# A change to a kernel

A Trainium2 kernel in raw Bass. Each change is traced through the code before it is run; then its result is given, and at the end why.

## The inputs

From the reference program:

~~~python
kernel_name = 'mk_adj_resnorm_d2_adj_r2_09e47f'
~~~

The reference program's inputs, by name, type and shape:

~~~text
x: float32 [8192, 64]
adj: float32 [8192, 8192]
L0_gnn_t: float32 [1]
L1_gnn_W_gat: float32 [64, 64]
L1_gnn_a_gat: float32 [128, 1]
L1_gnn_w_ih_e: float32 [192, 128]
L1_gnn_w_hh_e: float32 [192, 64]
L1_gnn_b_ih_e: float32 [192]
L1_gnn_b_hh_e: float32 [192]
L1_gnn_w_ih_n: float32 [192, 64]
L1_gnn_w_hh_n: float32 [192, 64]
L1_gnn_b_ih_n: float32 [192]
L1_gnn_b_hh_n: float32 [192]
~~~

## The kernel

This version passes the check below. Parts that the changes do not touch are left out, as marked.

~~~python
from contextlib import ExitStack
import concourse.bass as bass
from concourse import mybir
P = 128
Q = 32
G = P // Q
BANK = 512
D = 64
EPS = 1e-5
ALPHA = 0.2
NEG_INF = -9000000000000000.0
F_CONST, B_CONST, R_CONST = 1.0, 0.1, 0.01
# ... lines 13 to 23 left out
    def __init__(self, eng, sem, base=0):
        self.eng, self.sem, self.base, self.n = eng, sem, base, 0
# ... lines 26 to 29 left out
def build_gnn(nc, x, adj, w_gat, a_gat, w_ih_e, w_hh_e, b_ih_e, b_hh_e, w_ih_n, w_hh_n, b_ih_n, b_hh_n, out):
    N = adj.shape[0]
    GQ = N // G
    C = GQ // Q
    NB = N // P
    assert N % 8192 == 0 and x.shape[1] == D
    STRIP = 4 * BANK
    SPT = N // STRIP
    RING = 8
    TPB = RING // SPT
    LNG = 8
    GROUPS = C // LNG
    GC = C // 2
    XG = C // 4
    K = N // BANK
    UC = 16
    SLOTS = 4
    HC = 4
    RH = BANK // Q // 2
    U = 2 * (C // UC)
    MS = 4
    H = 2 * U
    RB = BANK // Q
    scratch = nc.dram_tensor("h_rows", (N, D), F32, kind="Internal").ap()
    stack = ExitStack()
    def sem(name):
        return stack.enter_context(nc.semaphore(name))
    def keep(name, shape, dt):
        return stack.enter_context(nc.sbuf_tensor(name, shape, dt))
    with stack:
        hk = keep("hk", [P, C, D], F32)
        parts = keep("parts", [P, C, 2, D], F32R)
        ring = keep("ring", [P, RING, STRIP], F32)
# ... lines 63 to 65 left out
        ps = stack.enter_context(nc.psum_tensor("ps", [P, 8, BANK], F32))
# ... lines 67 to 92 left out
        nat = keep("nat", [P, 4, D], F32)
        stage = keep("stage", [P, 4, D], F32)
# ... lines 95 to 102 left out
        xn = final[:, :, :].rearrange("p a m -> p (a m)").rearrange("p (c d) -> p c d", d=D)
        x2 = mask[:, :, :, :].rearrange("p s c i -> p (s c i)")
        slot_view = [at[:, i, :, :].rearrange("p c i -> p (c i)") for i in range(4)]
        pair = parts[:, C - 4:C, :, :].rearrange("p c e d -> p (c e d)").rearrange("p (t e m) -> p t e m", t=2, e=2)
# ... lines 107 to 110 left out
        sq = slot_view[3][:, 0:LNG * D].rearrange("p (c d) -> p c d", d=D)
# ... lines 112 to 115 left out
        wsum = [final[:, 2, :], at[:, 2, 1, :]]
        y = final[:, 7, 0:4 * D].rearrange("p (b d) -> p b d", d=D)
        yo = final[:, 7, 4 * D:8 * D].rearrange("p (b d) -> p b d", d=D)
        prob = [prob0, at[:, 2, 2, 0:4 * D].rearrange("p (b d) -> p b d", d=D)]
        ysq = hn[:, 0:4 * D].rearrange("p (b d) -> p b d", d=D)
        cnt = [tr, tz]
# ... lines 122 to 129 stand in the diff
        s_dsign = sem("diagonal_signs")
        s_raw = {prefix: [sem(f"{prefix}unit_loaded{i}") for i in range(SLOTS)] for prefix in ("f_", "g_")}
        s_miss, s_missed, s_flag = sem("misses_by_row"), sem("misses"), sem("flag_made")
        b = dict(locals())
        one_pass(nc, b)
def one_pass(nc, b):
    flag = b["flag"]
    first = First(nc, b)
    fast = Fast(nc, b, first)
    full = Full(nc, b)
    with nc.Block() as block:
        @block.sync
# ... lines 142 to 157 left out
            nc.tensor.matmul(b["ps"][0:1, HN, 0:b["K"]], b["one"][:, :], b["seen_k"][:, :], start=True,
                             stop=True).then_inc(b["s_missed"], 1)
# ... lines 160 to 185 left out
def load_unit(eng, b, prefix, k, v, groups=(0, 1, 2, 3)):
    RH, UC, GQ, slot = b["RH"], b["UC"], b["GQ"], v % b["SLOTS"]
    wide, rows = v // 2, v % 2
    raw = unit_view(b, slot).rearrange("p (f m) -> p f m", f=RH)
    for g in groups:
        eng.dma_start(
            raw[Q * g:Q * g + Q, :, :],
            b["adj"][bass.ds(k * BANK + rows * (RH * Q), RH * Q),
                     GQ * g + UC * Q * wide:GQ * g + UC * Q * (wide + 1)].rearrange(
                "(f ii) m -> ii f m", ii=Q)).then_inc(b["s_raw"][prefix][slot], 16)
def freed(v):
    return 4 * (v // 2) + v % 2 - 5
def unit_view(b, slot):
    return b["ring"][:, 2 * slot:2 * slot + 2, :].rearrange("p r m -> p (r m)")
def pair_view(t, pair):
    at = 2 * (pair % 2)
# ... lines 202 to 217 stand in the diff
    dve.wait_ge(fast.s["mask_ready"], K * b["H"])
    dve.wait_ge(b["s_counts"], 4)
    nc.vector.tensor_reduce(b["seen_k"][:, :], b["seen"][:, :].rearrange("p (k h) -> p k h", k=K), AX,
                            ALU.add).then_inc(s_miss, 1)
    nc.vector.tensor_reduce(b["count_k"][:, :], b["count"][:, :].rearrange("p (k e) -> p k e", k=K), AX,
                            ALU.add).then_inc(s_miss, 1)
    dve.wait_ge(s_miss, 2)
    nc.vector.tensor_tensor(out=b["seen_k"][:, :], in0=b["seen_k"][:, :], in1=b["count_k"][:, :],
                            op=ALU.subtract).then_inc(s_miss, 1)
    dve.wait_ge(b["s_missed"], 1)
    nc.vector.tensor_scalar(b["miss"][:, 0:K], b["ps"][0:1, HN, 0:K], 0.0, None, ALU.not_equal).then_inc(s_miss, 1)
    dve.wait_ge(s_miss, 4)
    nc.vector.tensor_reduce(b["miss"][:, K:K + 1], b["miss"][:, 0:K], AX, ALU.max).then_inc(s_miss, 1)
    dve.wait_ge(s_miss, 5)
    nc.vector.tensor_copy(b["flag"][:, :], b["miss"][:, K:K + 1]).then_inc(b["s_flag"], 1)
    dve.wait_ge(b["s_flag"], 1)
class First:
# ... lines 235 to 241 left out
        self.s = {n: b["sem"](n) for n in self.SEMS.split()}
        self.s_x = [b["sem"](f"x_loaded{i}") for i in range(4)]
        self.s_strip = [b["sem"](f"strip_loaded{i}") for i in range(b["RING"])]
        self.UNITS = b["LNG"] * b["SPT"]
    def load_x(self, eng, part):
        b = self.b
        cs = slice(part * b["C"] // 4, (part + 1) * b["C"] // 4)
        eng.dma_start(b["xn"][:, cs, :], b["x"].rearrange("(c p) d -> p c d", p=P)[:, cs, :]).then_inc(self.s_x[part], 16)
    def sync(self, sp):
        nc, b, s = self.nc, self.b, self.s
        N, STRIP, SPT, RING, TPB, C, adj = (b[n] for n in "N STRIP SPT RING TPB C adj".split())
# ... lines 253 to 255 left out
            sp.dma_start(b["ring"][:, slot, :], adj[bass.ds(P * tile, P), STRIP * strip:STRIP * (strip + 1)]
                         ).then_inc(self.s_strip[slot], 16)
        for part in range(4):
            sp.wait_ge(self.s_x[part], 16)
        for slot in range(RING):
            load(slot // SPT, slot % SPT, slot)
        with nc.allow_non_contiguous_dma(reason="the diagonal, once"):
            sp.dma_start(b["dnat"][:, :], adj.rearrange("i j -> (i j)")[0:N * N:N + 1].rearrange(
                "(b p) -> p b", p=P)).then_inc(s["diagonal_loaded"], 16)
        with sp.Fori(1, C // TPB) as body:
            for slot in range(RING):
                sp.wait_ge(s["gram_free"], 2 + (body - 1) * RING + slot + 1)
                carry(sp, b["s_carry"])
                sp.wait_ge(s["signs_summed"], (body - 1) * RING + slot + 1)
                carry(sp, b["s_carry"])
                load(body * TPB + slot // SPT, slot % SPT, slot)
# ... lines 272 to 278 stand in the diff
        pool.dma_start(wstage[0:D, 0, :], b["w_gat"]).then_inc(s_w, 16)
        for dup in range(2):
            for m in range(2):
                pool.dma_start(wstage[0:D, 2 + 6 * m + dup:2 + 6 * m + 6:2, :],
                               b["w_ih_e"].rearrange(gate_view, t=3)[:, :, D * m:D * m + D]).then_inc(s_w, 16)
# ... lines 284 to 292 left out
    def gpsimd(self, pool):
        nc, b, s = self.nc, self.b, self.s
        ident, pick, two, power, keep_x, sq, lsum = (b[n] for n in "ident pick two power keep_x sq lsum".split())
        LNG, XG, GC, GROUPS = b["LNG"], b["XG"], b["GC"], b["GROUPS"]
# ... lines 297 to 313 left out
        for half in range(2):
# ... lines 315 to 320 left out
        with pool.Fori(0, GROUPS - 1) as grp:
# ... lines 322 to 330 left out
            chain.after(nc.gpsimd.tensor_tensor(out=hg, in0=sq, in1=lsum[:, 1, :].unsqueeze(2).to_broadcast(wide),
                                                op=ALU.subtract))
            carry(pool, b["s_carry"])
            nc.gpsimd.tensor_tensor(out=sq, in0=hg, in1=hg, op=ALU.mult).then_inc(s["squares_ready"], 1)
            pool.wait_ge(s["variance_ready"], grp + 1)
            chain.after(nc.gpsimd.tensor_tensor(out=lsum[:, 3, :], in0=lsum[:, 2, :], in1=power[:, 0:LNG],
                                                op=ALU.pow))
# ... lines 338 to 354 stand in the diff
        pool.wait_ge(b["s_dsign"], 1)
        pool.wait_ge(s["signs_counted"], b["GROUPS"])
        nc.gpsimd.tensor_tensor(out=count[:, :], in0=count[:, :], in1=b["dsign"][:, :],
                                op=ALU.subtract).then_inc(s_counts, 1)
        pool.wait_ge(s_counts, 1)
# ... lines 360 to 363 left out
    def scalar(self, act):
        nc, b, s, ps = self.nc, self.b, self.s, self.b["ps"]
        x2, pair, signs, ring, rowsign = (b[n] for n in "x2 pair signs ring rowsign".split())
        LNG, SPT, RING, GROUPS, XG = (b[n] for n in "LNG SPT RING GROUPS XG".split())
        for part in range(2, 4):
            self.load_x(act, part)
        for q in range(XG):
            act.wait_ge(s["xt_transposed"], q + 1)
            nc.scalar.copy(x2[:, BANK * q:BANK * (q + 1)], ps[:, q % 4, :]).then_inc(s["high_ready"], 1)
        def make_pair(tile):
# ... lines 374 to 376 left out
            lo, hi = slice(0, D), slice(D, P)
# ... lines 378 to 388 left out
        nc.scalar.copy(wie[:, :, :, :].rearrange("p m t d -> p (m t d)"), ps[:, 5, 0:6 * D]).then_inc(kept, 1)
        nc.scalar.copy(whh[:, :, :].rearrange("p t (e d) -> p (t e) d", e=2),
                       ps[0:D, 6, 0:6 * D].rearrange("p (t d) -> p t d", d=D)).then_inc(kept, 1)
        nc.scalar.copy(wihn[:, :, :], ps[0:D, 4, D:4 * D].rearrange("p (t d) -> p t d", d=D)).then_inc(kept, 1)
        act.wait_ge(s["weight_products"], 1)
        nc.scalar.copy(va[:, 0, :], ps[:, 7, 0:2]).then_inc(kept, 1)
        nc.scalar.copy(va[:, 1, 0:1], ps[:, 7, 1:2]).then_inc(kept, 1)
        nc.scalar.copy(va[:, 1, 1:2], ps[:, 7, 0:1]).then_inc(kept, 1)
        nc.scalar.copy(w2[D:P, :, :], ps[D:P, 7, D:4 * D].rearrange("p (t d) -> p t d", d=D)).then_inc(kept, 1)
        act.wait_ge(kept, 9)
        nc.scalar.copy(w_edge[0:D, :, :], wie[0:D, 0, 0:2, :]).then_inc(kept, 1)
        nc.scalar.copy(w_edge[D:P, :, :], whh[:, 0:2, 0:D]).then_inc(kept, 1)
        nc.scalar.copy(w_node[0:D, :, :], whh[:, 0:2, D:2 * D]).then_inc(kept, 1)
        nc.scalar.copy(w_node[D:P, :, :], w2[D:P, 0:2, :]).then_inc(kept, 1)
        row_signs = rowsign.rearrange("p c s -> p (c s)")
        for unit in range(GROUPS * self.UNITS):
            grp, i = divmod(unit, self.UNITS)
            act.wait_ge(self.s_strip[unit % RING], (unit // RING + 1) * 16)
            if unit >= 2:
                act.wait_ge(s["signs_summed"], unit - 1)
            nc.scalar.activation(signs[:, unit % 2, :], ring[:, unit % RING, :], ACT.Sign,
                                 accum_out=row_signs[:, unit:unit + 1]).then_inc(s["signs_summed"], 1)
            tile = unit // SPT + 1
# ... lines 412 to 428 stand in the diff
        XG, SPT, TPB, RING, STRIP, C = (b[n] for n in "XG SPT TPB RING STRIP C".split())
        pe.wait_ge(s["ident_made"], 2)
        for q in range(XG):
            if q % (XG // 4) == 0:
                pe.wait_ge(self.s_x[q // (XG // 4)], 16)
            if q >= 4:
                pe.wait_ge(s["low_ready"], q - 3)
            for i in range(4):
                for half in range(2):
                    last = nc.tensor.matmul(ps[D * half:D * half + D, q % 4, P * i:P * i + P],
                                            xn[:, 4 * q + i, :], ident[:], start=True, stop=True,
                                            skip_group_check=True)
            last.then_inc(s["xt_transposed"], 1)
# ... lines 442 to 449 left out
        for o in range(6):
            last = nc.tensor.transpose(ps[0:D, 6, D * o:D * o + D], wstage[0:D, 14 + o, :], id64)
# ... lines 452 to 458 left out
        with pe.Fori(0, C // TPB) as body:
            for t in range(TPB):
                pe.wait_ge(s["pair_ready"], (body * TPB + t) * 3 + 3)
                for strip in range(SPT):
# ... lines 463 to 466 left out
                    for e in range(2):
                        for i in range(4):
                            cols = slice(STRIP * strip + BANK * i, STRIP * strip + BANK * (i + 1))
                            last = nc.tensor.matmul(ps[:, 4 * (n % 2) + i, :], pair[:, t % 2, e, :], x2[:, cols],
                                                    start=e == 0, stop=e == 1)
                    last.then_inc(s["gram_ready"], 1)
    def vector(self, dve):
        nc, b, s, ps = self.nc, self.b, self.s, self.b["ps"]
        x2, ring, bias, brz, bhn = (b[n] for n in "x2 ring bias brz bhn".split())
        RING, GROUPS, XG, C = b["RING"], b["GROUPS"], b["XG"], b["C"]
        hi = slice(D, P)
        dve.sem_inc(s["gram_free"], 2)
# ... lines 479 to 492 left out
        AT = {1: self.shift, 5: self.mean, 9: self.variance}
        def group(grp, first):
            chain = None if first else Chain(dve, s["vector_chain"], (grp - 1) * 3)
            for i in range(self.UNITS):
                if not first and i in AT:
                    AT[i](dve, grp - 1, chain)
                unit = grp * self.UNITS + i
# ... lines 500 to 530 left out
    def variance(self, dve, grp, chain):
# ... lines 532 to 539 left out
    def last_mean(self, dve):
        nc, b, chain = self.nc, self.b, self.chain
        hg, wide = self.last_group()
        lsum, sq, grp = b["lsum"], b["sq"], b["GROUPS"] - 1
# ... lines 544 to 549 left out
    def last_variance(self, dve):
        nc, b, chain = self.nc, self.b, self.chain
        hg, wide = self.last_group()
        lsum, sq, grp = b["lsum"], b["sq"], b["GROUPS"] - 1
        chain.after(nc.vector.tensor_tensor(out=hg, in0=sq, in1=lsum[:, 1, :].unsqueeze(2).to_broadcast(wide),
                                            op=ALU.subtract))
        chain.after(nc.vector.tensor_tensor(out=sq, in0=hg, in1=hg, op=ALU.mult))
# ... lines 557 to 561 left out
    def last_rows(self, dve):
# ... lines 563 to 568 left out
    def second_low(self, dve):
        nc, b = self.nc, self.b
        for q in (2, 3):
            cs = slice(q * b["C"] // 4, (q + 1) * b["C"] // 4)
            dve.wait_ge(b["s_hi"][1], q - 1)
            nc.vector.tensor_tensor(out=b["parts"][:, cs, 1, :], in0=b["hk"][:, cs, :],
                                    in1=b["parts"][:, cs, 0, :].bitcast(F32), op=ALU.subtract).then_inc(b["s_lo"][1], 1)
def make_not_diag(nc, pool, b):
    shift = b["U"] // 2
    nc.gpsimd.memset(b["not_diag"][:], 1.0).then_inc(b["s_nd"], 1)
    for g in range(G):
        pool.wait_ge(b["s_nd"], g + 1)
        nd = b["not_diag"][Q * g:Q * g + Q, g * shift + shift - 1, :]
        nc.gpsimd.affine_select(out=nd, in_=nd, compare_op=ALU.not_equal, fill=0.0, base=0,
                                pattern=[[-1, Q]], channel_multiplier=1).then_inc(b["s_nd"], 1)
    pool.wait_ge(b["s_nd"], G + 1)
def no_diagonal(nc, pool, b, prefix, k, u):
    U, UC, RH, SLOTS = b["U"], b["UC"], b["RH"], b["SLOTS"]
    start = (u % 2) * RH * Q
    raw = unit_view(b, u % SLOTS)[:, start:start + Q]
    diag = bass.AP(tensor=raw.tensor, offset=raw.offset, ap=[list(raw.ap[0]), [UC * Q + Q, RH], [1, Q]])
    pool.wait_ge(b["s_raw"][prefix][u % SLOTS], (k * (U // SLOTS) + u // SLOTS + 1) * (16 * G))
    carry(pool, b["s_carry"])
    return nc.gpsimd.tensor_tensor(
        out=diag, in0=diag,
        in1=b["not_diag"][:, bass.ds(k + (U // 2 - 1 - u // 2), 1), :].to_broadcast([P, RH, Q]), op=ALU.mult)
ACC_T, ACC_S, ACC_C = 0, 1, 2
# ... lines 596 to 641 stand in the diff
        H, HC, RH = self.H, b["HC"], b["RH"]
        lo, hi = slice(0, D), slice(D, P)
        sums, wsum, lows, co, ls, y = b["sums"][0], b["wsum"][0], b["lows"], b["co"], b["ls"], b["y"]
        hT, tr, tz, hn, nn = b["hT"], b["tr"], b["tz"], b["hn"], b["nn"]
        wide = [P, 4, D]
        CHAIN = 19
        def of(table, k):
            return b[table][:, bass.ds(k * 4, 4)]
        def turn(k, half, first):
            n = k * H + half
            pair, rows = half // 2, half % 2
            v = 2 * (pair // 2) + rows
            if pair % 2 == 0:
                dve.wait_ge(s["diagonal_out"], k * self.U + v + 1)
            if not (first and half < 4):
                dve.wait_ge(s["weighed_done"], n - rows - 2)
                dve.wait_ge(s["mask_ready"], n - rows - 2)
            raw = unit_view(b, v % b["SLOTS"]).rearrange("p (f c q) -> p f c q", f=RH, q=Q)
            to = pair_view(b["at"], pair)[:, :, RH * Q * rows:RH * Q * (rows + 1)]
            nc.vector.transpose(
# ... lines 662 to 669 stand in the diff
            nc.vector.tensor_tensor(out=sums[lo, :], in0=ps[lo, ACC_S, :], in1=lows[lo, :],
                                    op=ALU.add).then_inc(s["summed"], 1)
        def softmax(k, c):
            a, top = co[:, 0, :, 0], co[:, 2, :, 0]
            dve.wait_ge(s["by_row_ready"], k + 1)
# ... lines 675 to 679 left out
            c.after(nc.vector.tensor_tensor(out=co[:, 3, :, 0], in0=a, in1=top, op=ALU.subtract))
            nc.vector.tensor_scalar(co[:, 3, :, 1], top, -1.0, NEG_INF, ALU.mult, ALU.add).then_inc(s["logits_ready"], 1)
        def probabilities(k, c):
# ... lines 683 to 691 left out
        def scale(k, c):
            dve.wait_ge(s["probabilities_spread"], k + 1)
            dve.wait_ge(s["weighed_summed"], k + 1)
            nc.vector.tensor_tensor(out=wsum[hi, :], in0=ps[hi, IN, :], in1=wsum[hi, :],
                                    op=ALU.mult).then_inc(s["scaled"], 1)
        def reset(k, c):
            dve.wait_ge(s["tanh_r_ready"], k + 1)
            dve.wait_ge(s["h_part_ready"], k + 1)
            dve.wait_ge(s["gates"], k * 3 + 2)
            c.after(nc.vector.scalar_tensor_tensor(out=hn, in0=tr, scalar=1.0, in1=hn, op0=ALU.add, op1=ALU.mult))
            nc.vector.tensor_tensor(out=hn, in0=ps[:, IN, :], in1=hn, op=ALU.add).then_inc(s["new_input_ready"], 1)
        def update(k, c):
            dve.wait_ge(s["new_ready"], k + 1)
            dve.wait_ge(s["ht_ready"], (k + 1) * 3)
            dve.wait_ge(s["tanh_z_ready"], k + 1)
            c.after(nc.vector.tensor_tensor(out=hT, in0=hT, in1=nn, op=ALU.subtract))
            c.after(nc.vector.scalar_tensor_tensor(out=tz, in0=tz, scalar=1.0, in1=hT, op0=ALU.add, op1=ALU.mult))
            nc.vector.scalar_tensor_tensor(out=hT, in0=tz, scalar=0.5, in1=nn, op0=ALU.mult,
                                           op1=ALU.add).then_inc(s["state_ready"], 1)
        def residual(k, c):
            dve.wait_ge(s["turned_back"], k + 1)
# ... lines 713 to 721 stand in the diff
            c.after(nc.vector.tensor_tensor(out=y, in0=y, in1=ls[:, 1, :].unsqueeze(2).to_broadcast(wide),
                                            op=ALU.subtract))
        def variance(k, c):
# ... lines 725 to 763 stand in the diff
            if not (first and half < MS):
                act.wait_ge(s["added_done"], n - half % 2 - 2)
            cols = slice(RH * Q * (half % 2), RH * Q * (half % 2 + 1))
            nc.scalar.activation(
                pair_view(b["mask"], half // 2)[:, :, cols], pair_view(b["at"], half // 2)[:, :, cols].bitcast(U32),
                ACT.Sign, accum_out=b["seen"][:, bass.ds(n, 1)]).then_inc(s["mask_ready"], 1)
# ... lines 770 to 787 stand in the diff
        def exps(k):
            act.wait_ge(s["logits_ready"], k + 1)
            nc.scalar.activation(b["co"][:, 4, :, 0:2], b["co"][:, 3, :, 0:2], ACT.Exp).then_inc(s["exps_ready"], 1)
        def state_in(k):
            act.wait_ge(s["ht_turned"], k + 1)
            nc.scalar.copy(b["hT"], ps[:, MISC, :]).then_inc(s["ht_ready"], 1)
            nc.scalar.copy(b["sums"][0][hi, :], ps[hi, MISC, :]).then_inc(s["ht_ready"], 1)
            nc.scalar.copy(b["wsum"][0][lo, :], ps[lo, MISC, :]).then_inc(s["ht_ready"], 1)
        def gates(k):
            act.wait_ge(s["gates"], k * 3 + 1)
            nc.scalar.activation(b["tr"], ps[:, R, :], ACT.Tanh, bias=b["brz"][:, 0:1],
                                 scale=0.5).then_inc(s["tanh_r_ready"], 1)
            nc.scalar.activation(b["hn"], ps[:, HN, :], ACT.Identity, bias=b["bhn"][:, 0:1],
                                 scale=0.5).then_inc(s["h_part_ready"], 1)
            act.wait_ge(s["gates"], k * 3 + 3)
            nc.scalar.activation(b["tz"], ps[:, Z, :], ACT.Tanh, bias=b["brz"][:, 1:2],
                                 scale=0.5).then_inc(s["tanh_z_ready"], 1)
        def new(k):
# ... lines 806 to 825 stand in the diff
        with act.Fori(1, self.K - 1) as k:
# ... lines 827 to 833 stand in the diff
        lo, hi = slice(0, D), slice(D, P)
        h, parts = b["hk"], b["parts"][:, :, :, :].rearrange("p c e d -> p c (e d)")
        sums, wsum = b["sums"][0], b["wsum"][0]
# ... lines 837 to 846 stand in the diff
                o = ps[D * (cl % 2):D * (cl % 2) + D, ACC_T, :]
                last = mm(o, h[:, c, :], b["at"][:, half % 4, cl, :], start=c < 2, stop=c >= H * HC - 2)
            last.then_inc(s["weighed_done"], 1)
        def add(k, half, first):
            if half == 0 and not first:
                pe.wait_ge(s["added_low_copied"], k)
                pe.wait_ge(s["summed"], k)
            if first and half in (0, H // 2):
                pe.wait_ge(b["s_lo"][half // (H // 2)], 1 + half // (H // 2))
            pe.wait_ge(s["mask_ready"], k * H + half - half % 2 + 2)
            for cl in range(HC):
                c = half * HC + cl
                last = mm(ps[:, ACC_S, :], parts[:, c, :], b["mask"][:, half % MS, cl, :], start=c == 0,
                          stop=c == H * HC - 1)
            last.then_inc(s["added_done"], 1)
        def turn_h(k):
            pe.wait_ge(s["staged_loaded"], (k + 1) * 16)
            pe.wait_ge(s["y_read"], k + 1)
            for i in range(4):
                for half in range(2):
                    last = mm(ps[D * half:D * half + D, MISC, P * i:P * i + P], b["stage"][:, i, :], b["ident"][:],
                              start=True, stop=True)
            last.then_inc(s["ht_turned"], 1)
        def small(k):
            pe.wait_ge(s["summed"], k + 1)
            for q in range(4):
                last = mm(ps[:, HN, q:q + 1], sums[lo, P * q:P * q + P], b["va"][lo, 0, 0:1], start=True, stop=True)
            last.then_inc(s["by_row_ready"], 1)
        def spread(k):
            pe.wait_ge(s["probabilities_ready"], k + 1)
            for q in range(4):
                last = mm(ps[hi, IN, P * q:P * q + P], b["prob"][0][:, q, :], b["ident"][:, :], start=True, stop=True)
            last.then_inc(s["probabilities_spread"], 1)
        def gates(k):
# ... lines 881 to 883 left out
            def r_or_z(t, bank):
                mm(ps[lo, bank, :], b["w_edge"][:, t, :], sums, start=True, stop=True)
                mm(ps[hi, bank, :], b["w_node"][:, t, :], wsum, start=True, stop=True,
                   skip_group_check=True).then_inc(s["gates"], 1)
            r_or_z(0, R)
            mm(ps[lo, IN, :], b["wie"][lo, 0, 2, :], sums[lo, :], start=True, stop=True)
            mm(ps[hi, IN, :], b["w2"][hi, 2, :], wsum[hi, :], start=True, stop=True,
               skip_group_check=True).then_inc(s["gates"], 1)
            r_or_z(1, Z)
        def back(k):
            pe.wait_ge(s["state_ready"], k + 1)
            for q in range(4):
# ... lines 896 to 906 stand in the diff
                    for half in (2 * pair, 2 * pair + 1):
                        add(k, half, first)
        block(0, True, None)
        with pe.Fori(1, self.K) as k:
            block(k, False, k - 1)
        block(None, False, self.K - 1)
class Full:
    SEMS = (
        "diagonal_out turned split_ready mask_ready weighed_done added_done weighed_low_copied "
        "added_low_copied count_copied added_copied weighed_copied summed by_row_ready "
        "probabilities_ready exps_ready logits_ready probabilities_spread scaled ht_turned ht_ready "
# ... lines 918 to 920 left out
    def __init__(self, nc, b):
        self.nc, self.b = nc, b
        self.s = {n: b["sem"]("g_" + n) for n in self.SEMS.split()}
        self.N, self.K, self.U, self.H = b["N"], b["K"], b["U"], b["H"]
# ... lines 925 to 930 left out
    def sync(self, sp):
        b, s, U = self.b, self.s, self.U
        slots = b["SLOTS"]
# ... lines 934 to 949 left out
    def vector(self, dve):
        nc, b, s, ps = self.nc, self.b, self.s, self.b["ps"]
        H, HC, RB, N = self.H, b["HC"], b["RB"], self.N
        hi = slice(D, P)
        CHAIN = 32
        def turn(k, half):
            n = k * H + half
            wide, part = half // 4, half % 4
            if part == 0:
                dve.wait_ge(s["diagonal_out"], k * self.U + 2 * wide + 2)
            raw = b["ring"][:, 4 * (wide % 2):4 * (wide % 2) + 4, :].rearrange("p r m -> p (r m)").rearrange(
                "p (f c q) -> p f c q", f=RB, q=Q)
            nc.vector.transpose(
                b["at"][:, 0, :, :].rearrange("p c (f q) -> p f c q", q=Q),
                raw[:, :, HC * part:HC * part + HC, :]).then_inc(s["turned"], 1)
            dve.wait_ge(s["turned"], n + 1)
            for i, sign in enumerate((1.0, -1.0)):
                m = n * 2 + i
                dve.wait_ge(s["added_done"], m + 1)
                dve.wait_ge(s["weighed_done"], m + 1)
                nc.vector.tensor_scalar(b["at"][:, 1, :, :], b["at"][:, 0, :, :], sign, 0.0,
                                        ALU.mult, ALU.max).then_inc(s["split_ready"], 1)
                nc.vector.tensor_scalar(b["mask"][:, 0, :, :], b["at"][:, 0, :, :], sign, 0.0,
                                        ALU.mult, ALU.is_gt).then_inc(s["mask_ready"], 1)
                dve.wait_ge(s["split_ready"], m + 1)
                dve.wait_ge(s["mask_ready"], m + 1)
        def evac(k, c):
            dve.wait_ge(s["added_done"], self.products_done(k))
            for i in range(2):
                wsum, sums = b["wsum"][i][hi, :], b["sums"][i][0:D, :]
                nc.vector.tensor_copy(wsum, ps[hi, 3 * i + ACC_T, :]).then_inc(s["weighed_copied"], 1)
# ... lines 981 to 983 left out
                c.after(nc.vector.tensor_tensor(out=wsum, in0=wsum, in1=b["lows"][hi, :], op=ALU.add))
                dve.wait_ge(s["added_copied"], k * 2 + i + 1)
                dve.wait_ge(s["added_low_copied"], k * 2 + i + 1)
                nc.vector.tensor_tensor(out=sums, in0=sums, in1=b["lows"][0:D, :], op=ALU.add).then_inc(s["summed"], 1)
        def softmax(k, c):
# ... lines 989 to 1012 left out
        def probabilities(k, c):
# ... lines 1014 to 1027 left out
        def scale(k, c):
# ... lines 1029 to 1033 left out
        def reset(k, c):
# ... lines 1035 to 1041 left out
        def update(k, c):
# ... lines 1043 to 1059 left out
            nc.vector.tensor_tensor(out=y, in0=y, in1=b["nat"][:, :, :],
                                    op=ALU.add).then_inc(s["rows_used"], 1)
# ... lines 1062 to 1068 left out
            nc.vector.tensor_scalar(ls[:, 2, :], ls[:, 0, :], 1.0 / D, EPS, ALU.mult, ALU.add).then_inc(s["variance_ready"], 1)
        def result(k, c):
            dve.wait_ge(s["rstd_ready"], k + 1)
            dve.wait_ge(s["stored"], k * 16 + 16)
            nc.vector.tensor_tensor(out=b["yo"], in0=b["y"],
                                    in1=b["ls"][:, 3, :].unsqueeze(2).to_broadcast([P, 4, D]),
                                    op=ALU.mult).then_inc(s["result_ready"], 1)
# ... lines 1076 to 1082 left out
        dve.sem_inc(s["y_read"], 1)
        dve.sem_inc(s["rows_used"], 1)
        dve.sem_inc(s["stored"], 16)
        self.each_block(dve, body)
    def scalar(self, act):
        nc, b, s, ps = self.nc, self.b, self.s, self.b["ps"]
        hi = slice(D, P)
        def chunk_rows(k):
            return b["scratch"][bass.ds(k * BANK, BANK), :].rearrange("(b p) d -> p b d", p=P)
        def body(k, first):
# ... lines 1093 to 1113 left out
            nc.scalar.activation(b["tr"], ps[:, R, :], ACT.Tanh, bias=b["brz"][:, 0:1],
                                 scale=0.5).then_inc(s["tanh_r_ready"], 1)
            nc.scalar.activation(b["hn"], ps[:, HN, :], ACT.Identity, bias=b["bhn"][:, 0:1],
                                 scale=0.5).then_inc(s["h_part_ready"], 1)
# ... lines 1118 to 1128 left out
    def tensor(self, pe):
        nc, b, s, ps = self.nc, self.b, self.s, self.b["ps"]
        H, HC = self.H, b["HC"]
        lo, hi = slice(0, D), slice(D, P)
        h, parts = b["hk"], b["parts"][:, :, :, :].rearrange("p c e d -> p c (e d)")
# ... lines 1134 to 1203 left out
        pe.sem_inc(s["weighed_done"], 1)
        pe.sem_inc(s["added_done"], 1)
# ... lines 1206 to 1223 left out
~~~

## The check

Each version is built for the chip and then run in the instruction-level simulator with its race detector on. The run must end, and the outputs must be finite and agree with the reference within bounds. A version can fail by a data race, a semaphore race, a deadlock, NaN or inf, wrong values, a read of memory that it has not written, or a refusal by the build. The simulator fills memory that was never written with NaN and refuses most reads of bytes that still belong to an earlier tile. The race detector takes semaphore waits and drains, with what follows from them, as order. Queue order serves between TensorE's matmuls and transposes, except in the row-tile case below; on another engine it does not order a compute instruction's write after an earlier compute instruction's read, whatever the distance. It also counts as data races, when nothing orders them, two engines on one PSUM bank and 32-partition quadrant, reads included; two matmuls from different row tiles of one tiling mode into one bank and quadrant; and two Pool instructions in which different Q7 cores both read or both write the same 16 partitions, the cores being counted from each operand's start partition. A wait on an engine's compute instruction covers its earlier compute instructions. Most reads of SBUF or PSUM bytes last written under another tensor's name are refused, padding included.

## Change 1, to the kernel above

~~~diff
--- before.py
+++ after.py
@@ -122,8 +122,8 @@
         lows = nn
         s_carry = sem("carries_waits")
         s_nd = sem("not_diag_made")
-        s_scr = sem("h_stored")
-        s_hk = [sem("h_back_even"), sem("h_back_odd")]
+        s_scr, s_scr_last = sem("h_stored"), sem("h_last_stored")
+        s_hk, s_hk_last = [sem("h_back_even"), sem("h_back_odd")], sem("h_last_back")
         s_hi = [sem("high_first_half"), sem("high_second_half")]
         s_lo = [sem("low_first_half"), sem("low_second_half")]
         s_counts = sem("counts_ready")
@@ -202,16 +202,19 @@
     return t[:, at:at + 2, :, :].rearrange("p s c i -> p (s c) i")
 def h_rows(b, grp):
     return b["scratch"][P * b["LNG"] * grp:P * b["LNG"] * (grp + 1), :]
-def store_rows(eng, b, s_ln, grp):
+def wait_half_back(eng, b, half):
+    eng.wait_ge(b["s_hk"][half], 16 * (G - half))
+    if half == 1:
+        eng.wait_ge(b["s_hk_last"], 16)
+def store_rows(eng, b, s_ln, grp, stored):
     LNG = b["LNG"]
     eng.wait_ge(s_ln, grp + 1)
     eng.dma_start(h_rows(b, grp).rearrange("(c p) d -> p c d", p=P),
-                  b["xn"][:, LNG * grp:LNG * (grp + 1), :]).then_inc(b["s_scr"], 16)
-def rows_back(eng, b, grp):
+                  b["xn"][:, LNG * grp:LNG * (grp + 1), :]).then_inc(stored, 16)
+def rows_back(eng, b, grp, back):
     g, half, GC = grp // 2, grp % 2, b["GC"]
-    eng.wait_ge(b["s_scr"], 16 * (grp + 1))
     eng.dma_start(b["hk"][Q * g:Q * g + Q, GC * half:GC * (half + 1), :],
-                  h_rows(b, grp).rearrange("(c q) d -> q c d", q=Q)).then_inc(b["s_hk"][half], 16)
+                  h_rows(b, grp).rearrange("(c q) d -> q c d", q=Q)).then_inc(back, 16)
 def compare(nc, dve, b, fast):
     K, s_miss = b["K"], b["s_miss"]
     assert BANK * b["N"] < 1 << 24
@@ -272,7 +275,7 @@
         for u in range(b["SLOTS"]):
             sp.wait_ge(s["gram_free"], 2 + C * SPT - RING + 2 * (u + 1))
             sp.wait_ge(s["signs_summed"], C * SPT - RING + 2 * (u + 1))
-            load_unit(sp, b, "f_", 0, u)
+            load_unit(sp, b, "f_", 0, u, (0, 1))
     def load_weights(self, pool):
         nc, b, s_w, wstage = self.nc, self.b, self.s["weights_loaded"], self.b["wstage"]
         gate_view = "(t n) k -> n t k"
@@ -338,17 +341,17 @@
             carry(pool, b["s_carry"])
             nc.gpsimd.tensor_tensor(out=hg, in0=hg, in1=lsum[:, 3, :].unsqueeze(2).to_broadcast(wide),
                                     op=ALU.mult).then_inc(s["ln_done"], 1)
-        hk, parts = b["hk"], b["parts"]
-        pool.wait_ge(b["s_hk"][0], 16 * G)
-        nc.gpsimd.tensor_copy(parts[:, 0:GC, 0, :], hk[:, 0:GC, :]).then_inc(b["s_hi"][0], 1)
-        pool.wait_ge(b["s_hi"][0], 1)
-        nc.gpsimd.tensor_tensor(out=parts[:, 0:GC, 1, :], in0=hk[:, 0:GC, :],
-                                in1=parts[:, 0:GC, 0, :].bitcast(F32), op=ALU.subtract).then_inc(b["s_lo"][0], 1)
     def last_power(self, pool):
         nc, b, s = self.nc, self.b, self.s
         pool.wait_ge(s["variance_ready"], b["GROUPS"])
         nc.gpsimd.tensor_tensor(out=b["lsum"][:, 3, :], in0=b["lsum"][:, 2, :], in1=b["power"][:, 0:b["LNG"]],
                                 op=ALU.pow).then_inc(s["rstd_ready"], 1)
+    def first_low(self, pool):
+        nc, b = self.nc, self.b
+        pool.wait_ge(b["s_hi"][0], 2)
+        nc.gpsimd.tensor_tensor(out=b["parts"][:, 0:b["GC"], 1, :], in0=b["hk"][:, 0:b["GC"], :],
+                                in1=b["parts"][:, 0:b["GC"], 0, :].bitcast(F32),
+                                op=ALU.subtract).then_inc(b["s_lo"][0], 1)
     def count_rows(self, pool):
         nc, b, s = self.nc, self.b, self.s
         count, some, off, zeros, s_counts = b["count"], b["some"], b["off"], b["zeros"], b["s_counts"]
@@ -412,17 +415,25 @@
             if unit % SPT == 1 and tile < GROUPS * LNG:
                 make_pair(tile)
             if grp and i == 14:
-                store_rows(act, b, s["ln_done"], grp - 1)
-            if grp and i == 20:
-                rows_back(act, b, grp - 1)
+                store_rows(act, b, s["ln_done"], grp - 1, b["s_scr"])
+            if grp and i == 24:
+                act.wait_ge(b["s_scr"], 16 * grp)
+                rows_back(act, b, grp - 1, b["s_hk"][(grp - 1) % 2])
+            done = unit - (GROUPS * self.UNITS - RING)
+            if done in (3, 5, 7):
+                self.first_unit(act, done // 2 - 1)
+        self.first_unit(act, b["SLOTS"] - 1)
         act.wait_ge(s["diagonal_loaded"], 16)
         nc.scalar.activation(b["dsign"][:, :], b["dnat"][:, :], ACT.Sign).then_inc(b["s_dsign"], 1)
-    def second_high(self, act):
+    def first_unit(self, act, u):
+        act.wait_ge(self.s["gram_free"], 2 + self.UNITS * self.b["GROUPS"] - self.b["RING"] + 2 * (u + 1))
+        load_unit(act, self.b, "f_", 0, u, (2, 3))
+    def high(self, act, half):
         nc, b = self.nc, self.b
-        act.wait_ge(b["s_hk"][1], 16 * G)
-        for q in (2, 3):
+        wait_half_back(act, b, half)
+        for q in (2 * half, 2 * half + 1):
             cs = slice(q * b["C"] // 4, (q + 1) * b["C"] // 4)
-            nc.scalar.copy(b["parts"][:, cs, 0, :], b["hk"][:, cs, :]).then_inc(b["s_hi"][1], 1)
+            nc.scalar.copy(b["parts"][:, cs, 0, :], b["hk"][:, cs, :]).then_inc(b["s_hi"][half], 1)
     def tensor(self, pe):
         nc, b, s, ps = self.nc, self.b, self.s, self.b["ps"]
         ident, xn, wstage, wT, x2, pair = (b[n] for n in "ident xn wstage wT x2 pair".split())
@@ -596,46 +607,65 @@
 R, Z, IN, HN, MISC = 3, 4, 5, 6, 7
 class Fast:
     SEMS = (
-        "diagonal_out turned mask_ready weighed_done added_done weighed_low_copied added_low_copied "
+        "diagonal_out turned mask_ready weighed_done added_done weighed_copied added_low_copied "
         "weighed_summed summed by_row_ready logits_ready exps_ready probabilities_ready "
         "probabilities_spread scaled ht_turned ht_ready gates tanh_r_ready tanh_z_ready h_part_ready "
-        "new_input_ready new_ready state_ready turned_back y_read rows_loaded rows_used variance_ready "
+        "new_input_ready new_ready state_ready turned_back y_read rows_used variance_ready "
         "rstd_ready result_ready stored staged_loaded chain")
     def __init__(self, nc, b, first):
         self.nc, self.b, self.first = nc, b, first
         self.s = {n: b["sem"]("f_" + n) for n in self.SEMS.split()}
         self.N, self.K, self.U, self.H = b["N"], b["K"], b["U"], b["H"]
     def sync(self, sp):
-        b, s, U = self.b, self.s, self.U
+        b, s, U, K = self.b, self.s, self.U, self.K
         slots = b["SLOTS"]
-        last = b["GROUPS"] - 1
-        for u in range(slots, U):
-            if u == slots:
-                store_rows(sp, b, self.first.s["ln_done"], last)
-            if u == slots + 1:
-                rows_back(sp, b, last)
-            sp.wait_ge(s["turned"], freed(u))
-            load_unit(sp, b, "f_", 0, u, (0, 1))
-        with sp.Fori(1, self.K) as k:
-            for u in range(U):
+        def store(k):
+            sp.wait_ge(s["result_ready"], k + 1)
+            sp.dma_start(b["out"][bass.ds(k * BANK, BANK), :].rearrange("(b p) d -> p b d", p=P),
+                         b["yo"]).then_inc(s["stored"], 16)
+        def block(k, first, old):
+            for u in range(slots if first else 0, U):
                 sp.wait_ge(s["turned"], k * (2 * U) + freed(u))
                 load_unit(sp, b, "f_", k, u, (0, 1))
+                if old is not None and u == slots:
+                    store(old)
+        block(0, True, None)
+        block(1, False, None)
+        with sp.Fori(2, K) as k:
+            block(k, False, k - 2)
+        store(K - 2)
+        store(K - 1)
+        sp.wait_ge(s["stored"], 16 * (K + 1))
     def gpsimd(self, pool):
         nc, b, s = self.nc, self.b, self.s
         def power(k):
             pool.wait_ge(s["variance_ready"], k + 1)
             nc.gpsimd.tensor_tensor(out=b["ls"][:, 3, :], in0=b["ls"][:, 2, :], in1=b["power"][:, 0:4],
                                     op=ALU.pow).then_inc(s["rstd_ready"], 1)
-        def block(k, first):
+        def rows(k):
+            pool.wait_ge(s["rows_used"], k + 1)
+            pool.dma_start(b["stage"][:, :, :], b["scratch"][bass.ds(k * BANK, BANK), :].rearrange(
+                "(b p) d -> p b d", p=P)).then_inc(s["staged_loaded"], 16)
+        def block(k, prev):
             for u in range(self.U):
                 no_diagonal(nc, pool, b, "f_", k, u).then_inc(s["diagonal_out"], 1)
-                if first and u == 1:
-                    self.first.last_power(pool)
-        block(0, True)
+                if prev is None and u == 0:
+                    self.first.first_low(pool)
+                if prev is None and u == 1:
+                    pool.wait_ge(b["s_scr_last"], 16)
+                    rows_back(pool, b, last, b["s_hk_last"])
+                if prev is not None and u == 0:
+                    rows(prev)
+        last = b["GROUPS"] - 1
+        self.first.last_power(pool)
+        store_rows(pool, b, self.first.s["ln_done"], last, b["s_scr_last"])
+        block(0, None)
         self.first.count_rows(pool)
+        pool.wait_ge(b["s_scr"], 16 * last)
         with pool.Fori(1, self.K) as k:
-            block(k, False)
+            block(k, k - 1)
             power(k - 1)
+        rows(self.K - 1)
         power(self.K - 1)
     def vector(self, dve):
         nc, b, s, ps = self.nc, self.b, self.s, self.b["ps"]
@@ -662,8 +692,8 @@
                 to.rearrange("p c (f q) -> p f c q", q=Q),
                 raw[:, :, 2 * HC * (pair % 2):2 * HC * (pair % 2 + 1), :]).then_inc(s["turned"], 1)
         def weighed_sum(k, c):
-            dve.wait_ge(s["weighed_low_copied"], k + 1)
-            nc.vector.tensor_tensor(out=wsum[hi, :], in0=ps[hi, ACC_T, :], in1=lows[hi, :],
+            dve.wait_ge(s["weighed_copied"], 2 * k + 2)
+            nc.vector.tensor_tensor(out=wsum[hi, :], in0=wsum[hi, :], in1=lows[hi, :],
                                     op=ALU.add).then_inc(s["weighed_summed"], 1)
         def added_sum(k, c):
             dve.wait_ge(s["added_low_copied"], k + 1)
@@ -713,9 +743,9 @@
             nc.vector.tensor_tensor(
                 out=y, in0=ps[:, MISC, 0:4 * D].rearrange("p (b d) -> p b d", d=D),
                 in1=of("dnat", k).unsqueeze(2).to_broadcast(wide), op=ALU.mult).then_inc(s["y_read"], 1)
-            dve.wait_ge(s["rows_loaded"], (k + 1) * 16)
+            dve.wait_ge(s["staged_loaded"], (k + 1) * 16)
             dve.wait_ge(s["y_read"], k + 2)
-            nc.vector.tensor_tensor(out=y, in0=y, in1=b["nat"][:, :, :], op=ALU.add).then_inc(s["rows_used"], 1)
+            nc.vector.tensor_tensor(out=y, in0=y, in1=b["stage"][:, :, :], op=ALU.add).then_inc(s["rows_used"], 1)
             dve.wait_ge(s["rows_used"], k + 2)
             c.after(nc.vector.tensor_reduce(ls[:, 0, :], y, AX, ALU.add))
             c.after(nc.vector.tensor_scalar(ls[:, 1, :], ls[:, 0, :], 1.0 / D, None, ALU.mult))
@@ -725,39 +755,41 @@
             c.after(nc.vector.tensor_tensor(out=b["ysq"], in0=y, in1=y, op=ALU.mult))
             c.after(nc.vector.tensor_reduce(ls[:, 0, :], b["ysq"], AX, ALU.add))
             nc.vector.tensor_scalar(ls[:, 2, :], ls[:, 0, :], 1.0 / D, EPS, ALU.mult, ALU.add).then_inc(s["variance_ready"], 1)
-        def result(k, c):
+        def result(k):
             dve.wait_ge(s["rstd_ready"], k + 1)
             dve.wait_ge(s["stored"], k * 16 + 16)
             nc.vector.tensor_tensor(out=b["yo"], in0=y, in1=ls[:, 3, :].unsqueeze(2).to_broadcast(wide),
                                     op=ALU.mult).then_inc(s["result_ready"], 1)
-        AT = {3: (weighed_sum,), 4: (added_sum,), 6: (softmax, probabilities), 8: (scale,), 10: (reset,), 11: (update,),
-              14: (residual,), 15: (variance,), 16: (result,)}
-        SEAM = {1: self.first.last_mean, 2: self.first.last_variance, 3: self.first.last_rows, 8: self.first.second_low}
-        def block(k, first, prev):
+        AT = {4: (added_sum,), 5: (weighed_sum,), 6: (softmax,), 7: (probabilities,), 10: (scale,), 12: (reset,),
+              13: (update,), 15: (residual,), 16: (variance,)}
+        SEAM = {0: (self.first.last_mean, self.first.last_variance, self.first.last_rows), 8: (self.first.second_low,)}
+        def block(k, prev, old):
             c = None if prev is None else Chain(dve, s["chain"], prev * CHAIN)
             for half in range(H + 1):
-                if first and half in SEAM:
-                    SEAM[half](dve)
+                for step in SEAM.get(half, ()) if prev is None else ():
+                    step(dve)
+                if old is not None and half == 1:
+                    result(old)
                 for step in AT.get(half, ()) if c is not None else ():
                     step(prev, c)
                 if k is not None and half < H:
-                    turn(k, half, first)
+                    turn(k, half, prev is None)
             assert c is None or c.n == CHAIN, c.n
         dve.sem_inc(s["y_read"], 1)
         dve.sem_inc(s["rows_used"], 1)
         dve.sem_inc(s["stored"], 16)
         dve.wait_ge(self.first.s["signs_summed"], self.first.UNITS * b["GROUPS"])
         dve.wait_ge(self.first.s["gram_free"], 2 + self.first.UNITS * b["GROUPS"])
-        block(0, True, None)
-        with dve.Fori(1, self.K) as k:
-            block(k, False, k - 1)
-        block(None, False, self.K - 1)
+        block(0, None, None)
+        block(1, 0, None)
+        with dve.Fori(2, self.K) as k:
+            block(k, k - 1, k - 2)
+        block(None, self.K - 1, self.K - 2)
+        result(self.K - 1)
     def scalar(self, act):
         nc, b, s, ps = self.nc, self.b, self.s, self.b["ps"]
         H, U, MS, RH = self.H, self.U, b["MS"], b["RH"]
         lo, hi = slice(0, D), slice(D, P)
-        def chunk_rows(k):
-            return b["scratch"][bass.ds(k * BANK, BANK), :].rearrange("(b p) d -> p b d", p=P)
         def sign(k, half, first, last):
             n = k * H + half
             act.wait_ge(s["turned"], n + 1)
@@ -770,18 +802,10 @@
             u = 2 * (half // 4 + 2) + half % 2
             if half % 4 >= 2 and (u < U or not last):
                 load_unit(act, b, "f_", k + u // U, u % U, (2, 3))
-        def staged_rows(k, first):
-            if first:
-                act.wait_ge(b["s_scr"], 16 * b["GROUPS"])
-            else:
-                act.wait_ge(s["ht_turned"], k)
-            act.dma_start(b["stage"][:, :, :], chunk_rows(k)).then_inc(s["staged_loaded"], 16)
-        def rows(k):
-            act.wait_ge(s["rows_used"], k + 1)
-            act.dma_start(b["nat"][:, :, :], chunk_rows(k)).then_inc(s["rows_loaded"], 16)
-        def weighed_low(k):
+        def weighed_copies(k):
             act.wait_ge(s["weighed_done"], (k + 1) * H)
-            nc.scalar.copy(b["lows"][hi, :], ps[lo, ACC_T, :]).then_inc(s["weighed_low_copied"], 1)
+            nc.scalar.copy(b["lows"][hi, :], ps[lo, ACC_T, :]).then_inc(s["weighed_copied"], 1)
+            nc.scalar.copy(b["wsum"][0][hi, :], ps[hi, ACC_T, :]).then_inc(s["weighed_copied"], 1)
         def added_low(k):
             act.wait_ge(s["added_done"], (k + 1) * H)
             nc.scalar.copy(b["lows"][lo, :], ps[hi, ACC_S, :]).then_inc(s["added_low_copied"], 1)
@@ -806,20 +830,14 @@
             act.wait_ge(s["new_input_ready"], k + 1)
             nc.scalar.activation(b["nn"], b["hn"], ACT.Tanh,
                                  bias=b["bias"][:, 0, 2:3]).then_inc(s["new_ready"], 1)
-        def store(k):
-            act.wait_ge(s["result_ready"], k + 1)
-            act.dma_start(b["out"][bass.ds(k * BANK, BANK), :].rearrange("(b p) d -> p b d", p=P),
-                          b["yo"]).then_inc(s["stored"], 16)
-        AT = {1: (weighed_low, rows), 2: (added_low,), 5: (exps,), 6: (state_in,), 9: (gates,), 10: (new,), 16: (store,)}
+        AT = {1: (weighed_copies,), 2: (added_low,), 6: (exps,), 7: (state_in,), 11: (gates,), 12: (new,)}
         def block(k, first, prev, last):
             for half in range(H + 1):
                 if prev is not None:
                     for step in AT.get(half, ()):
                         step(prev)
-                if k is not None and half == 7:
-                    if first:
-                        self.first.second_high(act)
-                    staged_rows(k, first)
+                if first and half in (0, 7):
+                    self.first.high(act, 1 if half else 0)
                 if k is not None and half < H:
                     sign(k, half, first, last)
         block(0, True, None, False)
@@ -827,7 +845,6 @@
             block(k, False, k - 1, False)
         block(self.K - 1, False, self.K - 2, True)
         block(None, False, self.K - 1, True)
-        act.wait_ge(s["stored"], 16 * (self.K + 1))
     def tensor(self, pe):
         nc, b, s, ps = self.nc, self.b, self.s, self.b["ps"]
         H, HC, MS = self.H, b["HC"], b["MS"]
@@ -837,10 +854,9 @@
         mm = nc.tensor.matmul
         def weigh(k, half, first):
             if half == 0 and not first:
-                pe.wait_ge(s["weighed_low_copied"], k)
-                pe.wait_ge(s["weighed_summed"], k)
+                pe.wait_ge(s["weighed_copied"], 2 * k)
             if first and half in (0, H // 2):
-                pe.wait_ge(b["s_hk"][half // (H // 2)], 16 * G)
+                wait_half_back(pe, b, half // (H // 2))
             pe.wait_ge(s["turned"], k * H + half - half % 2 + 2)
             for cl in range(HC):
                 c = half * HC + cl
@@ -896,11 +912,11 @@
                 last = mm(ps[:, MISC, D * q:D * q + D], b["hT"][:, P * q:P * q + P], b["two"][:, :],
                           start=True, stop=True)
             last.then_inc(s["turned_back"], 1)
-        AT = {0: turn_h, 1: small, 2: spread, 3: gates, 5: back}
+        AT = {1: (small,), 2: (turn_h,), 3: (spread,), 4: (gates,), 6: (back,)}
         def block(k, first, prev):
             for pair in range(H // 2):
-                if prev is not None and pair in AT:
-                    AT[pair](prev)
+                for step in AT.get(pair, ()) if prev is not None else ():
+                    step(prev)
                 if k is not None:
                     for half in (2 * pair, 2 * pair + 1):
                         weigh(k, half, first)
~~~

### Trace

1. Hunks in order.
 - Semaphores: new `s_scr_last` and `s_hk_last`.
 - Helpers: `wait_half_back` is new; `store_rows` and `rows_back` take their semaphore as an argument.
 - `First.sync`: SP loads only groups 0 and 1 of units 0..3 into `ring`.
 - `First.gpsimd`: the high/low split of `parts` half 0 leaves; `first_low` is new.
 - `First.scalar`: `first_unit` makes ACT load groups 2 and 3; `rows_back` moves to i=24; `high` covers both halves.
 - `Fast.sync`: SP stores `yo`. `Fast.gpsimd`: Pool loads `stage` and stores the last group.
 - `Fast.vector`: `wsum` is summed in place, `stage` replaces `nat`, steps move, `result` comes one block later.
 - `Fast.scalar`: two copies from bank `ACC_T`; the DMA helpers leave. `Fast.tensor`: waits and step positions change.

2. Sizes for N=8192: C=64, SPT=4, RING=8, GROUPS=8, UNITS=32, K=16, U=8, H=16, SLOTS=4. The strip loop of ACT has 256 units, and `done = unit - 248`.

3. Are the row semaphores counted right? ACT stores groups 0..6, so `s_scr` ends at 112. At i=24 of group grp exactly grp stores have been issued, and the wait is `16 * grp`, the full total. `s_hk[0]` receives groups 0,2,4,6 = 64 and `s_hk[1]` receives 1,3,5 = 48, which match `16 * (G - half)`. Group 7 has its own semaphores, each reaching 16. No partial count of another DMA can meet these waits.

4. Who writes `stage` before its reads? `rows(k)` waits `rows_used >= k+1`. The base is 1, so k=0 passes at once, and k=1 needs residual(0). The scratch rows are complete: Pool waited `s_scr_last` 16 and `s_scr` 112. The older PE reader, turn_h(k-1), precedes back(k-1), whose `turned_back` DVE awaited before residual(k-1). Both readers are covered.

5. `wsum[hi]` is now written by ACT after `weighed_done` 16(k+1). PE's gates(k-1) reads it earlier in the PE stream, so that wait covers the read. DVE adds after `weighed_copied` 2k+2. `lows` aliases `nn`: update(k-1) on DVE at half 13 precedes turn(k,15), which PE needed for that `weighed_done`. PE's next overwrite of bank 0 waits `2 * k`, both copies. The two engines no longer share bank 0.

6. Does the new step order deadlock? Middle block k:
 - PE pair 0 `add` needs `summed` from DVE half 4; turns 0..3 need at most `weighed_done` 16k, so DVE arrives.
 - softmax at 6 needs small at pair 1; exps at ACT 6; probabilities at DVE 7; spread at pair 3.
 - scale at DVE 10 needs turn(k,9), hence `weighed_done` 16k+6, met by pair 2.
 - gates at pair 4; ACT 11; reset at 12; ACT new at 12; update at 13; back at pair 6; residual at 15.
 - turn(k,14) needs 16k+12, given by pair 5. The circle does not close on itself.

7. Late `result`: result(k-2) runs at half 1 of block k. power(k-2) ended Pool's block k-1, after variance(k-2) at half 16. The store waits `result_ready` k-1 after SP's load of unit 4. `y` is rewritten at half 15, after waits on DVE's own later increments (`state_ready` through `turned_back`). `ls[:,3]` is rewritten only after `variance_ready`, later than the read. SP's last wait, 16·17=272, matches base 16 plus 16 stores.

8. Seam at half 0: Pool does last_power, then the store, then no_diagonal(0,0). DVE runs last_mean, last_variance and last_rows before turn(0,0), so neither waits for the other in a ring. `first_low` waits `s_hi[0]` 2, both ACT copies. PE waits `s_lo[0]` 1 and `wait_half_back`.

9. `first_unit` on ACT overwrites ring slots 2u and 2u+1, partitions 64..127. SP's own copy of this load keeps two waits: `gram_free` for DVE and `signs_summed` for ACT's Sign reads. `first_unit` has only `gram_free`. Does something else order the DMA after ACT's Sign reads? Being on the ACT queue does not suffice: the Trainium skill's PSUM page says a sequencer waits only for dispatch of earlier engine instructions, not completion, and its DMA page says that semaphore waits happen on the issuing sequencer.
 - u=0 at unit 251: the loop waited `signs_summed >= 250`, so units 248 and 249 (slots 0,1) are done.
 - u=1 at unit 253: waited 252, covering 250 and 251 (slots 2,3).
 - u=2 at unit 255: waited 254, covering 252 and 253 (slots 4,5).
 - u=3 after the loop: slots 6 and 7 were read by units 254 and 255. The last wait stands at 254, which covers units 0..253 only.

10. Can `gram_free >= 2+256-8+8 = 258` cover units 254 and 255? It shows that the gram of unit 255 was consumed by DVE. PE's gram for tile 63 needs `pair_ready` 192; make_pair(63) is issued in ACT's unit 249, before Signs 254 and 255. Nothing printed makes `gram_free` depend on Signs 254 and 255. The DVE lines that increment it are left out. SP still waits on `signs_summed` beside `gram_free`, and Fast.vector waits for both, which speaks against an implied order.

11. So the DMA of `load_unit(act, b, "f_", 0, 3, (2, 3))` writes ring slots 6 and 7, which `nc.scalar.activation(signs..., ring[:, unit % RING, :]` for units 254 and 255 reads on the same partitions. No printed wait lies between. By the check, queue order on ACT does not order a write after an earlier compute instruction's read.

12. Weighing: in `First` and `Fast`, counts, in-place sums, step order and late stores all close. The one open place there is u=3 of `first_unit`, where a write follows reads with only the order of issue. It appears on every run unless the left-out DVE lines tie `gram_free` to `signs_summed`. The forecast is a data race on `ring`, with that hidden tie as the main doubt.

Verdict before the run: it fails with a data race (chance of passing: 36 in 100).

### Result

The version failed with a data race.

~~~text
RaceCondition: Single-core race (core 0)
WRITE(ring) without proper synchronization with prior op READ(ring) which is Activation instruction #496, but this WRITE is only synchronized with Activation instructions through #493. The current op is SDMA packets on HWDGE queue of Activation (qActDynamicHW) engines 0,1,2,3,4,5,6,7,8,9,10,11,12,13,14,15 (#22 on engine 0).
Prior Instruction I-1685 : ACT Activation wait:S[signs_summed]>=253 out=[dt.bfloat16@at_set+4096:[[16384, 128], [1, 2048]], dt.float32@at_set+7422:[[8192, 128], [1, 1]]] in=[dt.float32@ring_set+12288:[[16384, 128], [1, 2048]], 0, 1, 0] func=ActivationFunctionType.Sign  update:S[signs_summed]++1
Current Instruction I-1693 : ACT DMACopy wait:S[gram_free]>=258 out=[dt.float32@ring_set+1060864:[[16384, 32], [512, 8], [1, 512]]] in=[dt.float32@in_adj_set+2101760:[[8192, 32], [262144, 8], [1, 512]]] queue=qActDynamicHW mode=Copy oob_is_err=True cce_op=AluOpType.bypass single_packet=False ant_dge_precooked=True  update:S[f_unit_loaded3]+=16
~~~

## Trying a fix

Steps 9 to 11 found it. The Activation that waits `signs_summed` >= 253 is unit 254, reading slot 6 (12288 = 6·2048). The DMA raising `f_unit_loaded3` writes slots 6 and 7 from partition 64, behind `gram_free` >= 258 alone. `first_unit` needs SP's second wait, 256 for u=3.

~~~diff
--- before.py
+++ after.py
@@ -428,4 +428,5 @@
     def first_unit(self, act, u):
         act.wait_ge(self.s["gram_free"], 2 + self.UNITS * self.b["GROUPS"] - self.b["RING"] + 2 * (u + 1))
+        act.wait_ge(self.s["signs_summed"], self.UNITS * self.b["GROUPS"] - self.b["RING"] + 2 * (u + 1))
         load_unit(act, self.b, "f_", 0, u, (2, 3))
     def high(self, act, half):
~~~

The new waits are 250, 252, 254 and 256. The first three repeat what the strip loop had already waited for; the last covers units 254 and 255. Both Signs stand before it in ACT's program, so it cannot wait for later work. No count changes. The remaining risk is a second fault in the moved stores, `stage` loads or seam steps, which this run never reached; the orders traced for them hold on the printed lines. Chance of passing: 77 in 100.

The patched version passed the check.

The pass confirms that the `signs_summed` wait closes the race on slots 6 and 7 and that no second fault stood behind it in the check; the patched version was not run on a chip. It cures the fault. The group split between SP and ACT stays. What it gives up: at `u = 3` ACT waits for its own last two Signs before it issues the load. A wait for 256 before the last `first_unit` call alone would order the same reads, because the strip loop's waits already cover the first three calls.

## Why change 1 failed

The check's rule decides the case: on an engine other than TensorE, queue order does not put a write after an earlier compute instruction's read; semaphore waits and drains, with what follows from them, do. Before the change SP loaded all four groups behind both `gram_free` and `signs_summed`.

On a chip the hazard is real: the Trainium skill's PSUM page says that a sequencer awaits dispatch, not completion, so the DMA could overwrite bytes still being read.

The trace in hindsight. Steps 9 to 11 were the deciding ones, and the result bears them out.

Step 10 rested partly on left-out DVE lines; the result settles that doubt, since `gram_free` gave no cover for unit 254. Step 8 leans on left-out seam lines, and the patched version's pass found no fault there.

To carry over. When a load into a reused ring is split onto the engine that also reads the ring, check that each new issue is still ordered after every access that the waits of the original load covered, by a wait or an explicit drain of its own or by one already made on its engine. Check the last slots especially, where no later loop wait covers that engine's own final reads.
